# A change to a kernel

A Trainium2 kernel in raw Bass. Each change is traced through the code before it is run; then its result is given, and at the end why.

## The inputs

From the reference program:

~~~python
kernel_name = 'mk_flamingo_gated_d2_seqx_r8_d053f9'
~~~

The reference program's inputs, by name, type and shape:

~~~text
x: float32 [2, 512, 128]
ctx_1024: float32 [2, 77, 128]
g_xattn: float32 [2]
g_ffn: float32 [2]
L0_xattn_Wq: float32 [128, 512]
L0_xattn_Wkv: float32 [128, 1024]
L0_xattn_Wout: float32 [512, 128]
L0_xattn_gm: float32 [128]
L0_xattn_bm: float32 [128]
L0_xattn_gl: float32 [128]
L0_xattn_bl: float32 [128]
L0_ffn_w1: float32 [512, 128]
L0_ffn_conv_w: float32 [512, 1, 3]
L0_ffn_conv_b: float32 [512]
L0_ffn_w2: float32 [128, 512]
L1_xattn_Wq: float32 [128, 128]
L1_xattn_bq: float32 [128]
L1_xattn_Wk: float32 [128, 128]
L1_xattn_bk: float32 [128]
L1_xattn_Wv: float32 [128, 128]
L1_xattn_bv: float32 [128]
L1_xattn_Wo: float32 [128, 128]
L1_xattn_bo: float32 [128]
L1_ffn_gate_w: float32 [8, 128]
L1_ffn_wg: float32 [8, 64, 128]
L1_ffn_wu: float32 [8, 64, 128]
L1_ffn_wd: float32 [8, 128, 64]
L1_ffn_sg: float32 [64, 128]
L1_ffn_su: float32 [64, 128]
L1_ffn_sd: float32 [128, 64]
~~~

## The kernel

This version passes the check below. Parts that the changes do not touch are left out, as marked.

~~~python
from contextlib import ExitStack
import numpy as np
import concourse.bass as bass
from concourse import mybir
F32 = mybir.dt.float32
F32R = mybir.dt.float32r
BF16 = mybir.dt.bfloat16
U32 = mybir.dt.uint32
ALU = mybir.AluOpType
ACT = mybir.ActivationFunctionType
AX = mybir.AxisListType
P = 128
D = 128
B = 2
S = 512
C = 77
QT = S // P
NT = B * QT
H0, DH0 = 8, 64
IN0 = H0 * DH0
KEYS0 = S + C
KP = 5 * P
KEVEN = KEYS0 + 1
KA = 296
K0 = 512 - KA
HID = 512
HC = HID // P
H1, DH1 = 16, 8
HH = H1 // 2
E1, F1 = 8, 64
MH = E1 * F1
MT = MH + F1
EPS = 1e-5
MAGIC = float(1.5 * 2 ** 23)
SLOTS = 3
COLS = ["gl", "bl", "gm", "bm", "bq", "bqs", "bk", "bks", "bv", "gx0", "gx1", "gf0", "gf1"]
CONV_W = len(COLS)
CONV_B = CONV_W + 3 * HC
NCOL = CONV_B + HC + 1
K_ID, K_ONE, K_IOTA, K_MASK = 0, P, 2 * P, 2 * P + E1
K_CQ = K_MASK + H1
K_SQ = K_CQ + S
K_CK = K_SQ + S
K_SK = K_CK + C
NCONST = K_SK + C
def steps():
    def attention(b):
        out = []
        for h in range(H0):
            units = [("u", b, h, qt) for qt in range(QT)]
            out += units[:2]
            if h + 1 < H0:
                out += [("q", b, (h + 1) // 2)] * (h % 2) + [("k", b, h + 1)]
            if (b, h) == (0, 2):
                out += [("s", b)]
            out += units[2:3] + ([("o", b, h - 1)] if h else []) + units[3:]
        return out
    def begin(b):
        return [("x0", b)] + [("v", b, j) for j in range(3)] + [("q", b, 0), ("k", b, 0)]
    def rest(b):
        out = [("o", b, H0 - 1), ("-",), ("f1", b)] + [("f2", b, c) for c in range(HC)]
        out += [("f3", b, t) for t in range(QT)] + [("f4", b, t) for t in range(QT)]
        out += [("a3", b), ("a1", b), ("a2", b)]
        out += [("a4", b, t, h) for t in range(QT) for h in range(2)] + [("-",), ("-",)]
        out += [("a6", b), ("-",), ("m1", b), ("m3", b)]
        out += [("m2", b, t) for t in range(QT)] + [("m4", b, t) for t in range(QT)]
        return out
    def spread(few, many):
        out, done = [], 0
        for n, item in enumerate(many):
            out.append(item)
            until = (n + 1) * len(few) // len(many)
            out += few[done:until]
            done = until
        return out
    few = [item for item in rest(0) if item != ("-",)]
    return (begin(0) + attention(0) + begin(1) + spread(few, attention(1))
            + [("-",), ("-",)] + rest(1))
STEPS = steps()
AT = {item: n for n, item in enumerate(STEPS) if item != ("-",)}
REAL = [item for item in STEPS if item != ("-",)]
NTH = {item: n for n, item in enumerate(REAL)}
EAGER = ("q", "k", "v", "u", "o", "a4")
def upto(item):
    return sum(x[0] == item[0] for x in REAL[:NTH[item] + 1])
def mega_kernel(nc, x, ctx, ctxT, cols, wq, wk, wv, wout, w1T, w2T, l1w, bo, wgu, wdT, const, out):
    stack = ExitStack()
    with stack:
        def sb(name, shape, dt=F32):
            return stack.enter_context(nc.sbuf_tensor(name, shape, dt))
        def sem(name):
            return stack.enter_context(nc.semaphore(name))
        slots = [stack.enter_context(nc.psum_tensor(f"slot{i}", [P, 2 * 512], F32)) for i in range(SLOTS)]
        accs = [stack.enter_context(nc.psum_tensor(f"acc{i}", [P, 512], F32)) for i in range(2)]
        X = sb("X", [P, NT, D])
        CT = sb("CT", [C, B, D])
        CTT = sb("CTT", [P, B, C])
        COL = sb("COL", [P, NCOL])
        WQ = sb("WQ", [P, IN0])
        WK = sb("WK", [P, H0, P])
        WV = sb("WV", [P, IN0])
        WOUT = sb("WOUT", [P, H0, D])
# ... lines 103 to 105 left out
        BO = sb("BO", [1, D])
        WGU = sb("WGU", [P, 2 * MT + E1])
        WD = sb("WD", [P, 5, D])
        K = sb("K", [P, NCONST])
# ... lines 110 to 129 left out
        lg = sb("lg", [P, NT, E1])
        top = sb("top", [P, NT, 8])
        idx = sb("idx", [P, NT, 8], U32)
        idf = sb("idf", [P, NT, 8])
        rt = sb("rt", [P, NT, 4])
        hot = sb("hot", [P, NT, 2, E1])
        cwt = sb("cwt", [P, NT, E1])
        XN = sb("XN", [P, NT, D])
        CN = sb("CN", [C, B, D])
        LT = sb("LT", [P, B, KEVEN])
        XQT = X2T = X3T = LT[:, :, 0:S]
        Q = sb("Q", [P, 2, 2, S], F32R)
        KH = sb("KH", [P, 2, KEVEN], F32R)
        KL = sb("KL", [P, 2, KEVEN], F32R)
        V = sb("V", [P, 5, H0, 2, DH0], F32R)
        PR = sb("PR", [P, SLOTS, KP])
        PH = sb("PH", [P, 2, 5, 2 * P], F32R)
        PL = sb("PL", [P, 2, 5, 2 * P], F32R)
        OT = sb("OT", [P, 2, S])
# ... lines 149 to 152 left out
        YC = sb("YC", [P, HC, S])
        TH = sb("TH", [P, 2, S])
        QM = sb("QM", [P, 2, HID])
        QB = sb("QB", [P, 4, HID], BF16)
        QBT = sb("QBT", [P, 2, HID], BF16)
        RC = sb("RC", [P, 2, S])
        Q1 = sb("Q1", [P, S])
        K1 = sb("K1", [P, B, C])
        KBD = sb("KBD", [P, H1, C])
# ... lines 162 to 164 left out
        A1 = sb("A1", [P, QT, D])
        A1T = sb("A1T", [P, S])
        X3 = X1
        HB = TH
        SHT = sb("SHT", [P, QT, F1])
        HM = sb("HM", [P, QT, MT])
        HT = sb("HT", [P, 2, KP])
        Y = X
        names = ["x0", "x1", "ctx", "cols", "wq", "wk", "wv", "const", "wout", "ffn", "l1", "moe"]
        ld = {n: sem(f"ld_{n}") for n in names}
# ... lines 175 to 185 left out
        lt_ready = sem("lt_ready")
# ... lines 187 to 232 left out
        x3t_ready = sem("x3t_ready")
        logits_copied = sem("logits_copied")
        logits_ready = sem("logits_ready")
        exps_ready = sem("exps_ready")
        shared_tanh = sem("shared_tanh")
        shared_ready = sem("shared_ready")
        weights_ready = sem("weights_ready")
        gate_tanh = sem("gate_tanh")
        hid_ready = sem("hid_ready")
        hidw_ready = sem("hidw_ready")
        ht_ready = sem("ht_ready")
        ym_done = sem("ym_done")
        y_ready = sem("y_ready")
        block = stack.enter_context(nc.Block())
        heads_out = [item for item in REAL if item[0] == "o"]
        def value_chunks(j):
            return [(0, 2 * j, P), (1, 2 * j + 1, P)] if j < 2 else [(0, 4, C)]
        def last_read(item):
            n = upto(item)
            return {"u": (pt_ready, n), "x0": (lt_ready, 2 * n), "v": (v_ready, 2 * n - n // 3), "q": (q_ready, 2 * n), "k": (k_ready, n),
                    "s": (wmean_ready, n), "o": (o_added, QT * n), "f1": (xqt_ready, n), "f2": (conv_done, n),
                    "f3": (rounded, n), "f4": (x2_ready, n), "a3": (kv1_ready, n), "a1": (x2t_ready, n),
                    "a2": (q1_ready, n), "a4": (a1_ready, n), "a6": (x3_ready, n), "m1": (x3t_ready, n),
                    "m3": (shared_ready, n), "m2": (hid_ready, n), "m4": (y_ready, n)}[item[0]]
        def slot(item):
            return slots[NTH[item] % SLOTS]
        def col(name):
            return COL[:, COLS.index(name):COLS.index(name) + 1]
        def walk(first, second, third):
            for i in range(len(STEPS) + 2):
                stages = [(f, STEPS[i - k]) for k, f in enumerate((first, second, third))
                          if 0 <= i - k < len(STEPS) and STEPS[i - k] != ("-",)]
                if i < len(STEPS) and STEPS[i][0] not in EAGER and first is not None:
                    stages.reverse()
                for f, item in stages:
                    f(item)
        @block.sync
        def _(sp):
            xv = x.rearrange("(t p) d -> p t d", p=P)
            for b in range(B):
                sp.dma_start(X[:, b * QT:(b + 1) * QT, :], xv[:, b * QT:(b + 1) * QT, :]).then_inc(ld[f"x{b}"], 16)
            sp.dma_start(WV[:], wv).then_inc(ld["wv"], 16)
            sp.dma_start(WK[:], wk.rearrange("p (h c) -> p h c", h=H0)).then_inc(ld["wk"], 16)
            sp.dma_start(W2[:], w2T.rearrange("(c p) d -> p c d", p=P)).then_inc(ld["ffn"], 16)
            sp.dma_start(W1[:], w1T).then_inc(ld["ffn"], 16)
            sp.dma_start(WOUT[:], wout.rearrange("(h p) d -> p h d", p=P)).then_inc(ld["wout"], 16)
            sp.dma_start(L1W[:], l1w.rearrange("p (k d) -> p k d", d=D)).then_inc(ld["l1"], 16)
            sp.dma_start(BO[:], bo).then_inc(ld["l1"], 16)
            sp.dma_start(CTT[:], ctxT.rearrange("p (b c) -> p b c", b=B)).then_inc(ld["l1"], 16)
            sp.dma_start(WGU[:], wgu).then_inc(ld["moe"], 16)
            sp.dma_start(WD[:], wdT.rearrange("(c p) d -> p c d", p=P)).then_inc(ld["moe"], 16)
            ov = out.rearrange("(t p) d -> t p d", p=P)
            for t in range(NT):
                sp.wait_ge(y_ready, t + 1)
                sp.dma_start(ov[t], Y[:, t, :]).then_inc(stored, 16)
            sp.wait_ge(stored, 16 * NT)
        @block.gpsimd
        def _(pool):
            pool.memset(mhalf[:], -0.5).then_inc(pool_const, 1)
            pool.memset(LT[:, :, KEYS0:KEVEN], 0.0).then_inc(lt_pad, 1)
            pool.memset(PR[:], 0.0).then_inc(pad_ready, 1)
            pool.wait_ge(pool_const, 1)
            def rstd(n, b):
                r = slice(b * QT, (b + 1) * QT)
                pool.wait_ge(var_ready[n], b + 1)
                pool.tensor_tensor(vex[:, n, r], vex[:, n, r], mhalf[:, r], ALU.pow).then_inc(rstd_ready[n], 1)
            rstd(0, 0)
            pool.wait_ge(varc_ready, 1)
            pool.tensor_tensor(vec[:], vec[:], mhalf[0:C, 0:B], ALU.pow).then_inc(rstdc_ready, 1)
            rstd(0, 1)
            for item in REAL:
                if item[0] == "o" and item[2] == H0 - 1:
                    rstd(1, item[1])
                if item[0] == "f4" and item[2] == QT - 1:
                    rstd(2, item[1])
                if item[0] == "a6":
                    rstd(3, item[1])
                if item[0] == "m2":
                    _, b, t = item
                    m = b * QT + t
                    pool.wait_ge(weights_ready, b + 1)
                    pool.wait_ge(hid_ready, m + 1)
                    hm = HM[:, m % QT, 0:MH].rearrange("p (e f) -> p e f", e=E1)
                    pool.tensor_tensor(hm, hm, cwt[:, m, :].unsqueeze(2).broadcast_to([P, E1, F1]),
                                       ALU.mult).then_inc(hidw_ready, 1)
        @block.tensor
        def _(pe):
            def turn(dst, src, p=P):
                return pe.transpose(dst, src, ident[0:p, 0:p])
            def turn_tiles(W, b, n):
                for t in range(QT):
                    pe.wait_ge(xn_ready[n], b * QT + t + 1)
                    mm = turn(W[:, t * P:(t + 1) * P], XN[:, b * QT + t, :])
                return mm
            def front(item):
                kind, b = item[0], item[1]
                W = slot(item)
                if NTH[item] >= SLOTS:
                    pe.wait_ge(*last_read(REAL[NTH[item] - SLOTS]))
                if kind == "x0":
                    if b == 0:
                        pe.wait_ge(ld["const"], 16)
                    turn_tiles(W, b, 0)
                    pe.wait_ge(cn_ready, b + 1)
                    mm = turn(W[:, S:S + C], CN[:, b, :], C)
                elif kind == "v":
                    j = item[2]
                    pe.wait_ge(lt_ready, 2 * (b + 1))
                    pe.wait_ge(ld["wv"], 16)
                    for n, c, w in value_chunks(j):
                        mm = pe.matmul(W[0:w, n * 512:n * 512 + 512], LT[:, b, c * P:c * P + w], WV[:],
                                       start=True, stop=True)
                elif kind == "q":
                    hp = item[2]
                    pe.wait_ge(ld["wq"], 16)
                    mm = pe.matmul(W[:, 0:S], WQ[:, hp * P:(hp + 1) * P], LT[:, b, 0:S], start=True, stop=True)
                elif kind == "k":
                    h = item[2]
                    pe.wait_ge(ld["wk"], 16)
                    pe.wait_ge(lt_pad, 1)
                    pe.matmul(W[:, K0:512], WK[:, h, :], LT[:, b, 0:KA], start=True, stop=True)
                    mm = pe.matmul(W[:, 512:K0 + KEVEN], WK[:, h, :], LT[:, b, KA:KEVEN], start=True, stop=True)
                elif kind == "u":
                    _, b, h, qt = item
                    g = b * H0 + h
# ... lines 358 to 363 left out
                elif kind == "o":
                    n = upto(item)
                    pe.wait_ge(ot_ready, n)
                    pe.wait_ge(ld["wout"], 16)
                    for t in range(QT):
                        mm = pe.matmul(W[:, t * D:(t + 1) * D], OT[:, (n - 1) % 2, t * P:(t + 1) * P],
# ... lines 370 to 417 left out
                elif kind == "m3":
                    pe.wait_ge(x3t_ready, b + 1)
                    pe.wait_ge(ld["moe"], 32)
                    for t in range(QT):
                        mm = pe.matmul(W[:, t * 256:t * 256 + 2 * F1 + E1], X3T[:, b, t * P:(t + 1) * P],
                                       WGU[:, 2 * MH:], start=True, stop=True)
                elif kind == "m2":
                    t = item[2]
                    xt = X3T[:, b, t * P:(t + 1) * P]
                    pe.matmul(W[:, 0:MH], xt, WGU[:, 0:MH], start=True, stop=True)
                    mm = pe.matmul(W[:, MH:2 * MH], xt, WGU[:, MH:2 * MH], start=True, stop=True)
                elif kind == "m4":
                    m = b * QT + item[2]
                    pe.wait_ge(hidw_ready, m + 1)
                    pe.wait_ge(shared_ready, b + 1)
                    for c in range(HC):
                        turn(W[:, c * P:(c + 1) * P], HM[:, m % QT, c * P:(c + 1) * P])
                    mm = turn(W[0:F1, 512:512 + P], HM[:, m % QT, MH:MT])
                mm.then_inc(front_done, 1)
            def back(item):
                kind, b = item[0], item[1]
                W = slot(item)
# ... lines 440 to 495 left out
                    pe.wait_ge(pt1_ready, n)
                    for e in range(HH):
                        he = h * HH + e
                        mm = pe.matmul(slot(item)[:, e * (DH1 + 1):(e + 1) * (DH1 + 1)],
                                       PT1[:, (n - 1) % 2, e * P:(e + 1) * P], V1[:, b, he, :], start=True, stop=True)
                    mm.then_inc(pv1_done, 1)
            walk(front, back, tail)
        @block.scalar
        def _(act):
            act.dma_start(K[:], const).then_inc(ld["const"], 16)
            act.dma_start(COL[:], cols).then_inc(ld["cols"], 16)
            act.dma_start(CT[:], ctx.rearrange("(b c) d -> c b d", b=B)).then_inc(ld["ctx"], 16)
            act.dma_start(WQ[:], wq).then_inc(ld["wq"], 16)
            act.wait_ge(ld["cols"], 16)
            act.activation(tg[:], COL[:, COLS.index("gx0"):COLS.index("gx0") + 4], ACT.Tanh).then_inc(gates_ready, 1)
            def first(item):
                kind, b = item[0], item[1]
                W, n = slot(item), upto(item)
                if kind == "u":
# ... lines 515 to 517 left out
                    if n > SLOTS:
                        act.wait_ge(prob_turned, n - SLOTS)
                    s, qt = (n - 1) % SLOTS, item[3]
                    act.activation(PR[:, s, 0:KEYS0], W[:, K0:K0 + KEYS0], ACT.Exp, bias=nm0[:, s:s + 1],
                                   accum_out=sum0[:, b, item[2], qt:qt + 1]).then_inc(prob_ready, 1)
                    return
                if kind in ("o", "s", "a2", "a3"):
# ... lines 525 to 593 left out
            def second(item):
# ... lines 595 to 609 left out
                elif kind == "a4":
# ... lines 611 to 613 left out
                    act.activation(PT1[:, (n - 1) % 2, :], W[0:C, :], ACT.Copy).then_inc(pt1_ready, 1)
            def third(item):
                if item[0] == "u" and item[3] == QT - 1:
                    n = upto(item) // QT
                    act.wait_ge(pv_done, 2 * n)
                    if n > 2:
                        act.wait_ge(front_done, NTH[heads_out[n - 3]] + 1)
                    act.activation(OT[:, (n - 1) % 2, :], accs[(n - 1) % 2][:, :], ACT.Copy).then_inc(ot_ready, 1)
            walk(first, second, third)
        @block.vector
        def _(dve):
            steps_done = [0]
            def link(ins):
                steps_done[0] += 1
                ins.then_inc(dve_step, 1)
                dve.wait_ge(dve_step, steps_done[0])
            def link_all(instructions):
                for ins in instructions:
                    steps_done[0] += 1
                    ins.then_inc(dve_step, 1)
                dve.wait_ge(dve_step, steps_done[0])
            def stats(n, src, m):
                link(dve.bn_stats(bnx[:, n, m, :], src[:, m, :]))
                return dve.bn_aggr(mvx[:, n, m, :], bnx[:, n, m, :])
            def all_stats(n, src, b):
                tiles = range(b * QT, (b + 1) * QT)
                link_all([dve.bn_stats(bnx[:, n, m, :], src[:, m, :]) for m in tiles])
                link_all([dve.bn_aggr(mvx[:, n, m, :], bnx[:, n, m, :]) for m in tiles])
            def variance(n, b, twice=False):
                r = slice(b * QT, (b + 1) * QT)
                s1, s2 = (1.0 + EPS, EPS * EPS) if twice else (1.0, EPS)
                dve.tensor_scalar(vex[:, n, r], mvx[:, n, r, 1], s1, s2, ALU.mult, ALU.add).then_inc(var_ready[n], 1)
            def normalise(n, src, m, out, signal):
                return dve.tensor_scalar(out, src[:, m, :], mvx[:, n, m, 0:1], vex[:, n, m:m + 1],
                                         ALU.subtract, ALU.mult).then_inc(signal, 1)
# ... lines 649 to 667 left out
            def first(item):
# ... lines 669 to 715 left out
                elif kind == "s":
# ... lines 717 to 724 left out
                    dve.tensor_scalar(W1Q[:], W1[:], -1.0, None, ALU.max).then_inc(w1q_ready, 1)
                    dve.tensor_scalar(W2Q[:], w2f, -1.0, None, ALU.max).then_inc(w2q_ready, 1)
                    dve.tensor_scalar(cw[:], COL[:, CONV_W:CONV_W + 3 * HC], ws[:, 1, 0:1], None,
                                      ALU.mult).then_inc(conv_scaled, 1)
                    dve.wait_ge(gates_ready, 1)
                    link(dve.tensor_tensor(g2[:], tg[:, 2:3], ws[:, 1, 1:2], ALU.mult))
                elif kind == "f2":
# ... lines 732 to 736 left out
                    dve.scalar_tensor_tensor(out=y[:, 0:S - 1], in0=W[:, 1:S], scalar=cw[:, 3 * c + 2:3 * c + 3],
                                             in1=y[:, 0:S - 1], op0=ALU.mult, op1=ALU.add).then_inc(conv_done, 1)
                elif kind == "f3":
                    m = b * QT + item[2]
                    a = aq2[:, m, :]
                    link(dve.tensor_reduce(a[:, 0:1], W[:, 0:HID], AX.X, ALU.max, apply_absolute_value=True))
                    link(dve.tensor_scalar(a[:, 0:1], a[:, 0:1], 0.5, 1e-5, ALU.mult, ALU.max))
                    link(dve.reciprocal(a[:, 1:2], a[:, 0:1]))
                    dve.tensor_scalar(a[:, 2:3], a[:, 1:2], 127.0 / 2, None, ALU.mult).then_inc(scale_ready, 1)
                    link(dve.tensor_scalar(a[:, 3:4], a[:, 0:1], 1.0 / 127, g2[:, 0:1], ALU.mult, ALU.mult))
                elif kind == "a3":
                    link(dve.tensor_copy(V1[:, b, :, 0:DH1],
                                         W[0:C, 512:512 + D].rearrange("p (h d) -> p h d", h=H1)))
                    link(dve.memset(V1[:, b, :, DH1:DH1 + 1], 1.0))
                    link_all([dve.scalar_tensor_tensor(out=RC[:, k, 0:C], in0=W[:, k * P:k * P + C],
                                                       scalar=col(("bk", "bks")[k]), in1=K[:, o:o + C],
                                                       op0=ALU.add, op1=ALU.mult) for k, o in enumerate((K_CK, K_SK))])
                    link(dve.tensor_tensor(K1[:, b, :], RC[:, 0, 0:C], RC[:, 1, 0:C], ALU.add))
# ... lines 755 to 757 left out
                elif kind == "a2":
                    link_all([dve.scalar_tensor_tensor(out=RC[:, k, :], in0=W[:, k * S:(k + 1) * S],
                                                       scalar=col(("bq", "bqs")[k]), in1=K[:, o:o + S],
                                                       op0=ALU.add, op1=ALU.mult) for k, o in enumerate((K_CQ, K_SQ))])
                    dve.tensor_tensor(Q1[:, :], RC[:, 0, :], RC[:, 1, :], ALU.add).then_inc(q1_ready, 1)
                elif kind == "a4":
                    w = W[:, :].rearrange("p (k c) -> p k c", k=2)[:, :, 0:4 * C].rearrange("p k (h c) -> p k h c", c=C)
# ... lines 765 to 769 left out
                    dve.tensor_tensor(S1[:, s, :].rearrange("p (k h c) -> p k h c", k=2, c=C), w,
                                      mx.unsqueeze(3).broadcast_to([P, 2, 4, C]), ALU.subtract).then_inc(shifted, 1)
                elif kind == "m3":
                    wv = W[:, :].rearrange("p (t c) -> p t c", t=QT)
                    dve.tensor_copy(lg[:, r, :], wv[:, :, 2 * F1:2 * F1 + E1]).then_inc(logits_copied, 1)
                    dve.wait_ge(logits_copied, n)
                    link_all([dve.max(top[:, m, :], lg[:, m, :]) for m in range(b * QT, (b + 1) * QT)])
                    link_all([dve.max_index(idx[:, m, :], top[:, m, :], lg[:, m, :])
                              for m in range(b * QT, (b + 1) * QT)])
                    dve.tensor_tensor(lg[:, r, :], lg[:, r, :], top[:, r, 0:1].broadcast_to([P, QT, E1]),
                                      ALU.subtract).then_inc(logits_ready, 1)
                    link(dve.tensor_copy(idf[:, r, 0:2], idx[:, r, 0:2]))
                    iota = K[:, K_IOTA:K_IOTA + E1].unsqueeze(1).broadcast_to([P, QT, E1])
                    link_all([dve.tensor_tensor(hot[:, r, k, :], iota, idf[:, r, k:k + 1].broadcast_to([P, QT, E1]),
                                                ALU.is_equal) for k in range(2)])
                    link(dve.tensor_tensor(hot[:, r, 0, :], hot[:, r, 0, :], hot[:, r, 1, :], ALU.add))
                    dve.wait_ge(shared_tanh, n)
                    sh = HM[:, :, MH:MT]
                    link(dve.scalar_tensor_tensor(out=sh, in0=SHT[:], scalar=1.0, in1=wv[:, :, 0:F1],
                                                  op0=ALU.add, op1=ALU.mult))
                    link(dve.scalar_tensor_tensor(out=sh, in0=sh, scalar=0.5, in1=wv[:, :, F1:2 * F1],
                                                  op0=ALU.mult, op1=ALU.mult))
                    dve.wait_ge(exps_ready, n)
                    link(dve.tensor_reduce(rt[:, r, 0], lg[:, r, :], AX.X, ALU.add))
                    link(dve.reciprocal(rt[:, r, 1], rt[:, r, 0]))
                    link(dve.scalar_tensor_tensor(out=cwt[:, r, :], in0=lg[:, r, :], scalar=0.5, in1=hot[:, r, 0, :],
                                                  op0=ALU.mult, op1=ALU.mult))
                    dve.tensor_tensor(cwt[:, r, :], cwt[:, r, :], rt[:, r, 1:2].broadcast_to([P, QT, E1]),
                                      ALU.mult).then_inc(weights_ready, 1)
                    dve.wait_ge(weights_ready, n)
                    dve.sem_inc(shared_ready, 1)
                elif kind == "m2":
                    m = b * QT + item[2]
                    dve.wait_ge(gate_tanh, n)
                    link(dve.scalar_tensor_tensor(out=HM[:, m % QT, 0:MH], in0=HB[:, (n - 1) % 2, :], scalar=1.0,
                                                  in1=W[:, 0:MH], op0=ALU.add, op1=ALU.mult))
                    dve.tensor_tensor(HM[:, m % QT, 0:MH], HM[:, m % QT, 0:MH], W[:, MH:2 * MH], ALU.mult).then_inc(hid_ready, 1)
            def second(item):
                kind, b = item[0], item[1]
                W, n = slot(item), upto(item)
                if kind == "x0" and b == 0:
                    dve.wait_ge(rstd_ready[0], 2)
                    for m in range(QT, NT):
                        normalise(0, X, m, XN[:, m, :], xn_ready[0])
                    dve.wait_ge(ld["const"], 16)
                    dve.tensor_copy(identb[:], ident).then_inc(identb_ready, 1)
                elif kind == "k" and n == 3:
                    dve.wait_ge(ld["ffn"], 32)
                    dve.tensor_reduce(ws[:, 0, 0:1], W1[:], AX.X, ALU.add,
                                      apply_absolute_value=True).then_inc(wsum_ready, 1)
# ... lines 820 to 827 left out
                elif kind == "f2":
                    c = item[2]
                    dve.wait_ge(tanh_done, n)
                    dve.scalar_tensor_tensor(out=YC[:, c, :], in0=TH[:, (n - 1) % 2, :], scalar=1.0,
                                             in1=YC[:, c, :], op0=ALU.add, op1=ALU.mult).then_inc(silu_ready, 1)
                elif kind == "f3":
                    dve.wait_ge(rounded, n)
# ... lines 835 to 838 left out
                elif kind == "f4":
                    m = b * QT + item[2]
                    dve.wait_ge(f_done, n)
                    dve.scalar_tensor_tensor(out=X2[:, m, :], in0=W[:, 512:512 + D], scalar=aq2[:, m, 3:4],
                                             in1=X1[:, m, :], op0=ALU.mult, op1=ALU.add).then_inc(x2_ready, 1)
                    dve.wait_ge(x2_ready, n)
                    link(stats(2, X2, m))
                    if item[2] == QT - 1:
                        variance(2, b)
                elif kind == "a6":
                    r = slice(b * QT, (b + 1) * QT)
                    dve.wait_ge(ya_done, n)
                    dve.scalar_tensor_tensor(out=X3[:, r, :], in0=W[:, 512:1024].rearrange("p (t d) -> p t d", t=QT),
                                             scalar=tg[:, 1:2], in1=X2[:, r, :], op0=ALU.mult,
                                             op1=ALU.add).then_inc(x3_ready, 1)
                    dve.wait_ge(x3_ready, n)
                    all_stats(3, X3, b)
                    variance(3, b)
                elif kind == "m4":
                    m = b * QT + item[2]
                    dve.wait_ge(ym_done, n)
                    dve.scalar_tensor_tensor(out=Y[:, m, :], in0=W[:, 640:640 + D], scalar=tg[:, 3:4],
                                             in1=X3[:, m, :], op0=ALU.mult, op1=ALU.add).then_inc(y_ready, 1)
            def third(item):
                kind, b = item[0], item[1]
                n = upto(item)
# ... lines 865 to 892 left out
                                      o[:, :, 0:DH1], rec.unsqueeze(2).broadcast_to([P, HH, DH1]),
                                      ALU.mult).then_inc(a1_ready, 1)
                elif kind == "a6":
                    dve.wait_ge(rstd_ready[3], b + 1)
                    for m in tiles:
                        normalise(3, X3, m, XN[:, m, :], xn_ready[3])
            walk(first, second, third)
def constants():
    k = np.zeros((P, NCONST), np.float32)
    k[:, K_ID:K_ID + P] = np.eye(P)
    k[:, K_ONE:K_ONE + P] = 1.0
    k[:, K_IOTA:K_IOTA + E1] = np.arange(E1)
    k[:, K_MASK:K_MASK + H1] = np.arange(P)[:, None] // DH1 == np.arange(H1)[None]
    inv_freq = (1.0 / 10000.0 ** (np.arange(0, DH1, 2, dtype=np.float32) / np.float32(DH1))).astype(np.float32)
    half = DH1 // 2
    row = np.arange(P) % DH1
    sign = np.where(row < half, -1.0, 1.0).astype(np.float32)[:, None]
    for n, cos, sin in ((S, K_CQ, K_SQ), (C, K_CK, K_SK)):
        t = np.arange(n, dtype=np.float32) / np.float32(n)
        angle = ((np.float32(10.0) * t)[None, :] * inv_freq[row % half][:, None]).astype(np.float32)
        k[:, cos:cos + n] = np.cos(angle)
        k[:, sin:sin + n] = np.sin(angle) * sign
    return k
def kernel(**inputs):
# ... lines 917 to 925 left out
    cols = np.concatenate([
        np.stack([row[n] for n in COLS], 1),
        a["L0_ffn_conv_w"].reshape(HC, P, 3).transpose(1, 0, 2).reshape(P, 3 * HC),
        a["L0_ffn_conv_b"].reshape(HC, P).T,
        np.full((P, 1), MAGIC, np.float32)], 1)
# ... lines 931 to 950 left out
    args = [nc.dram_tensor(n, v.shape, mybir.dt.from_np(v.dtype), kind="ExternalInput").ap()
            for n, v in arrays.items()]
    args.append(nc.dram_tensor("out_0", (NT * P, D), F32, kind="ExternalOutput").ap())
# ... lines 954 to 957 left out
~~~

## The check

Each version is built for the chip and then run in the instruction-level simulator with its race detector on. The run must end, and the outputs must be finite and agree with the reference within bounds. A version can fail by a data race, a semaphore race, a deadlock, NaN or inf, wrong values, a read of memory that it has not written, or a refusal by the build. The simulator fills memory that was never written with NaN and refuses most reads of bytes that still belong to an earlier tile.

## Change 1, to the kernel above

~~~diff
--- before.py
+++ after.py
@@ -43,46 +43,183 @@
 K_CK = K_SQ + S
 K_SK = K_CK + C
 NCONST = K_SK + C
-def steps():
-    def attention(b):
-        out = []
+def items():
+    out = []
+    for b in range(B):
+        out += [("x0", b), ("q", b, 0), ("k", b, 0)] + [("v", b, j) for j in range(3)]
         for h in range(H0):
-            units = [("u", b, h, qt) for qt in range(QT)]
-            out += units[:2]
             if h + 1 < H0:
                 out += [("q", b, (h + 1) // 2)] * (h % 2) + [("k", b, h + 1)]
-            if (b, h) == (0, 2):
-                out += [("s", b)]
-            out += units[2:3] + ([("o", b, h - 1)] if h else []) + units[3:]
-        return out
-    def begin(b):
-        return [("x0", b)] + [("v", b, j) for j in range(3)] + [("q", b, 0), ("k", b, 0)]
-    def rest(b):
-        out = [("o", b, H0 - 1), ("-",), ("f1", b)] + [("f2", b, c) for c in range(HC)]
+            out += [("u", b, h, qt) for qt in range(QT)] + [("o", b, h)]
+        if b == 0:
+            out += [("s", b)]
+        out += [("f1", b)] + [("f2", b, c) for c in range(HC)]
         out += [("f3", b, t) for t in range(QT)] + [("f4", b, t) for t in range(QT)]
-        out += [("a3", b), ("a1", b), ("a2", b)]
-        out += [("a4", b, t, h) for t in range(QT) for h in range(2)] + [("-",), ("-",)]
-        out += [("a6", b), ("-",), ("m1", b), ("m3", b)]
-        out += [("m2", b, t) for t in range(QT)] + [("m4", b, t) for t in range(QT)]
-        return out
-    def spread(few, many):
-        out, done = [], 0
-        for n, item in enumerate(many):
-            out.append(item)
-            until = (n + 1) * len(few) // len(many)
-            out += few[done:until]
-            done = until
-        return out
-    few = [item for item in rest(0) if item != ("-",)]
-    return (begin(0) + attention(0) + begin(1) + spread(few, attention(1))
-            + [("-",), ("-",)] + rest(1))
-STEPS = steps()
-AT = {item: n for n, item in enumerate(STEPS) if item != ("-",)}
-REAL = [item for item in STEPS if item != ("-",)]
-NTH = {item: n for n, item in enumerate(REAL)}
-EAGER = ("q", "k", "v", "u", "o", "a4")
+        out += [("a3", b), ("a1", b), ("a2", b)] + [("a4", b, t, h) for t in range(QT) for h in range(2)]
+        out += [("a6", b), ("m1", b), ("m3", b)] + [("m2", b, t) for t in range(QT)]
+        out += [("m4", b, t) for t in range(QT)]
+    return out
+ITEMS = items()
+KINDS = {kind: [x for x in ITEMS if x[0] == kind] for kind in dict(x[:1] * 2 for x in ITEMS)}
+PLACE = {x: KINDS[x[0]].index(x) + 1 for x in ITEMS}
+ENGINE = {"F": "PE", "B": "PE", "T": "PE", "A": "ACT", "D": "DVE", "P": "POOL"}
 def upto(item):
-    return sum(x[0] == item[0] for x in REAL[:NTH[item] + 1])
+    return PLACE[item]
+LAST={"x0":"A1","v":"D1","q":"D1","k":"D1","u":"D2","o":"D1","s":"D1","f1":"A1","f2":"D1","f3":"A1","f4":"D2","a3":"D1","a1":"A1","a2":"D1","a4":"D3","a6":"D2","m1":"A1","m3":"D2","m2":"D1","m4":"D2"}
+def deps(x):
+    k,b=x[0],x[1]; n=PLACE[x]
+    def nth(kind,m): return KINDS[kind][m-1]
+    S={}
+    if k=="x0":
+        S["F"]=(1.0,[(("x0",0),"D2")] if b else [])
+        S["A1"]=(1.0,["F"])
+        if b==0: S["D2"]=(1.6,["F"])
+    elif k=="v":
+        S["F"]=(1.9 if x[2]<2 else .95,[(("x0",b),"A1")])
+        S["A1"]=(1.15 if x[2]<2 else .6,["F"]+([(("u",0,7,3),"T")] if b else []))
+        S["D1"]=(1.4 if x[2]<2 else .7,["A1"])
+    elif k=="q":
+        S["F"]=(.95,[(("x0",b),"A1")])
+        S["A1"]=(1.05,["F"]+([(nth("u",8*(n-2)),"B")] if n>2 else []))
+        S["D1"]=(1.3,["A1"])
+    elif k=="k":
+        S["F"]=(1.3,[(("x0",b),"A1")])
+        S["A1"]=(.7,["F"]+([(nth("u",4*(n-2)),"B")] if n>2 else []))
+        S["D1"]=(.75,["A1"])
+        if n==3: S["D2"]=(1.3,[])
+    elif k=="u":
+        _,b,h,qt=x; g=b*8+h
+        S["F"]=(.6,[(("q",b,h//2),"D1"),(("k",b,h),"D1")])
+        S["D1"]=(.70,["F"]+([(nth("u",n-3),"A1")] if n>3 else []))
+        S["A1"]=(.75,["D1"]+([(nth("u",n-3),"B")] if n>3 else []))
+        S["B"]=(.7,["A1"])
+        S["A2"]=(.6,["B"]+([(nth("u",2*((n-1)//2-1)),"T")] if n>4 else []))
+        S["D2"]=(.75,["A2"])
+        if qt%2:
+            p=["D2",(("v",b,2),"D1")]
+            if qt==1 and g>=2: p.append((nth("u",4*(g-1)),"A3"))
+            S["T"]=(1.3,p)
+        if qt==3:
+            S["A3"]=(.6,["T"]+([(nth("o",n//4-2),"F")] if n//4>2 else []))
+    elif k=="o":
+        S["F"]=(1.3,[(("u",b,x[2],3),"A3")])
+        S["D1"]=(1.6 if x[2]<7 else 3.0,["F"])
+        if x[2]==7:
+            S["P"]=(1.0,["D1"]); S["D3"]=(4.3,["P"])
+    elif k=="s":
+        S["F"]=(.3,[(("k",0,2),"D2")]); S["D1"]=(3.2,["F"])
+    elif k=="f1":
+        S["F"]=(.7,[(("o",b,7),"D3")]); S["A1"]=(.5,["F",(("k",b,7),"F"),(("q",b,3),"F"),(("v",b,2),"F")])
+    elif k=="f2":
+        S["F"]=(1.1,[(("f1",b),"A1"),(("s",0),"D1")])
+        S["A1"]=(.7,["F"]+([(("f3",0,3),"F")] if b else []))
+        S["D1"]=(1.5,["A1"]+([(("m2",0,3),"D1")] if b else []))
+        S["A2"]=(.55,["D1"]+([(nth("f2",n-2),"D2")] if n>2 else []))
+        S["D2"]=(.65,["A2"])
+    elif k=="f3":
+        S["F"]=(.7,[(("f2",b,3),"D2")]); S["D1"]=(1.4,["F"]); S["A1"]=(.7,["D1"]+([(nth("f3",n-2),"D2")] if n>2 else []))
+        S["D2"]=(.4,["A1"]+([(nth("f4",n-4),"A1")] if n>4 else []))
+    elif k=="f4":
+        S["F"]=(.4,[(("f3",b,x[2]),"D2")]); S["A1"]=(.5,["F"]+([(nth("f4",n-2),"B")] if n>2 else []))
+        S["B"]=(.4,["A1"]); S["D2"]=(1.0,["B"])
+        if x[2]==3:
+            S["P"]=(1.0,["D2"]); S["D3"]=(1.1,["P"])
+    elif k=="a3":
+        S["F"]=(1.2,[]); S["D1"]=(3.3,["F"]+([(("a4",0,3,1),"F")] if b else []))
+    elif k=="a1":
+        S["F"]=(.7,[(("f4",b,3),"D3"),(("f2",b,3),"F")]); S["A1"]=(.5,["F"])
+    elif k=="a2":
+        S["F"]=(2.2,[(("a1",b),"A1")]); S["D1"]=(2.3,["F"]+([(("a4",0,3,1),"F")] if b else []))
+    elif k=="a4":
+        S["F"]=(1.5,[(("a2",b),"D1"),(("a3",b),"D1")]); S["D1"]=(1.6,["F"]+([(nth("a4",n-3),"B")] if n>3 else []))
+        S["A1"]=(.65,["D1"]); S["B"]=(1.1,["A1"]); S["A2"]=(.95,["B"]+([(nth("a4",n-2),"T")] if n>2 else []))
+        S["T"]=(2.5,["A2"]); S["D3"]=(.5,["T"]+([(("a6",0),"F")] if b else []))
+    elif k=="a6":
+        S["F"]=(.7,[(("a4",b,3,1),"D3")]); S["A1"]=(.6,["F"]); S["B"]=(2.2,["A1"]); S["D2"]=(2.2,["B"]); S["P"]=(1.,["D2"]); S["D3"]=(1.1,["P"])
+    elif k=="m1":
+        S["F"]=(.7,[(("a6",b),"D3")]); S["A1"]=(.5,["F",(("a2",b),"F")])
+    elif k=="m3":
+        S["F"]=(1.5,[(("m1",b),"A1")]); S["D1"]=(1.3,["F"]); S["A1"]=(.5,["D1"]); S["D2"]=(2.7,["A1"]+([(("m4",0,3),"F")] if b else []))
+    elif k=="m2":
+        S["F"]=(2.2,[(("m1",b),"A1")]); S["A1"]=(.5,["F"]+([(nth("m2",n-2),"D1")] if n>2 else [])); S["D1"]=(1.35,["A1"]+([(nth("m4",n-4),"F")] if n>4 else []))
+        S["P"]=(1.05,["D1",(("m3",b),"D2")])
+    elif k=="m4":
+        S["F"]=(.7,[(("m2",b,x[2]),"P"),(("m3",b),"D2")]); S["A1"]=(.65+.3,["F"]+([(nth("m4",n-2),"B")] if n>2 else []))
+        S["B"]=(1.2,["A1"]); S["D2"]=(.35,["B"])
+    return S
+def build():
+    table, before = {}, {}
+    for x in ITEMS:
+        for st, (cost, preds) in deps(x).items():
+            table[x, st] = [cost, [p if isinstance(p, tuple) else (x, p) for p in preds]]
+            if (x[0], st) in before:
+                table[x, st][1].append((before[x[0], st], st))
+            before[x[0], st] = x
+    return table
+T=build()
+SUCC={t:[] for t in T}
+for t,(c,p) in T.items():
+    for q in p:
+        assert q in T,(t,q)
+        SUCC[q].append(t)
+def tail_len():
+    memo={}
+    def f(t):
+        if t in memo: return memo[t]
+        memo[t]=T[t][0]+.15+max([f(s) for s in SUCC[t]],default=0)
+        return memo[t]
+    for t in T: f(t)
+    return memo
+CP=tail_len()
+SEM=.15
+WIN=.1
+def schedule(prio, slots=3, reserve=None):
+    left={t:len(p) for t,(c,p) in T.items()}
+    ready={e:[] for e in("PE","ACT","DVE","POOL")}
+    free={e:0.0 for e in ready}
+    slot_free=[0.0]*slots; slot_of={}; occupied=[None]*slots
+    fin={}
+    rt={t:0.0 for t in T}
+    avail={e:set() for e in ready}
+    for t in T:
+        if left[t]==0: avail[ENGINE[t[1][0]]].add(t)
+    order={e:[] for e in ready}
+    n=0
+    while n<len(T):
+        best=None
+        for e,av in avail.items():
+            if not av: continue
+            fs=min([s for i,s in enumerate(slot_free) if occupied[i] is None],default=None)
+            cand=[]
+            for t in av:
+                s=max(free[e],rt[t])
+                if t[1]=="F":
+                    if fs is None: continue
+                    s=max(s,fs)
+                cand.append((s,t))
+            if not cand: continue
+            m=min(s for s,_ in cand)
+            s,t=max((c for c in cand if c[0]<=m+WIN),key=lambda c:prio[c[1]])
+            if best is None or s<best[0]: best=(s,e,t)
+        if best is None: return 1e9,None,None
+        s,e,t=best
+        x,st=t
+        if st=="F":
+            i=min((i for i in range(slots) if occupied[i] is None),key=lambda i:slot_free[i])
+            occupied[i]=x; slot_of[x]=i
+        f=s+T[t][0]; fin[t]=f; free[e]=f; avail[e].discard(t); order[e].append(t); n+=1
+        if st==LAST[x[0]]:
+            i=slot_of[x]; occupied[i]=None; slot_free[i]=f+SEM
+        for q in SUCC[t]:
+            left[q]-=1
+            r=f+(0.07 if ENGINE[q[1][0]]==e else SEM)
+            rt[q]=max(rt[q],r)
+            if left[q]==0: avail[ENGINE[q[1][0]]].add(q)
+    return max(fin.values()),order,(slot_of,fin)
+MAKESPAN, ORDER, (SLOT_OF, _) = schedule(CP)
+REAL = [x for x, st in ORDER["PE"] if st == "F"]
+NTH = {x: n for n, x in enumerate(REAL)}
+HAD = {x: next((y for y in reversed(REAL[:n]) if SLOT_OF[y] == SLOT_OF[x]), None) for n, x in enumerate(REAL)}
 def mega_kernel(nc, x, ctx, ctxT, cols, wq, wk, wv, wout, w1T, w2T, l1w, bo, wgu, wdT, const, out):
     stack = ExitStack()
     with stack:
@@ -244,7 +381,7 @@
         ym_done = sem("ym_done")
         y_ready = sem("y_ready")
         block = stack.enter_context(nc.Block())
-        heads_out = [item for item in REAL if item[0] == "o"]
+        heads_out = KINDS["o"]
         def value_chunks(j):
             return [(0, 2 * j, P), (1, 2 * j + 1, P)] if j < 2 else [(0, 4, C)]
         def last_read(item):
@@ -255,17 +392,12 @@
                     "a2": (q1_ready, n), "a4": (a1_ready, n), "a6": (x3_ready, n), "m1": (x3t_ready, n),
                     "m3": (shared_ready, n), "m2": (hid_ready, n), "m4": (y_ready, n)}[item[0]]
         def slot(item):
-            return slots[NTH[item] % SLOTS]
+            return slots[SLOT_OF[item]]
         def col(name):
             return COL[:, COLS.index(name):COLS.index(name) + 1]
-        def walk(first, second, third):
-            for i in range(len(STEPS) + 2):
-                stages = [(f, STEPS[i - k]) for k, f in enumerate((first, second, third))
-                          if 0 <= i - k < len(STEPS) and STEPS[i - k] != ("-",)]
-                if i < len(STEPS) and STEPS[i][0] not in EAGER and first is not None:
-                    stages.reverse()
-                for f, item in stages:
-                    f(item)
+        def walk(engine, stages):
+            for item, stage in ORDER[engine]:
+                stages[stage](item)
         @block.sync
         def _(sp):
             xv = x.rearrange("(t p) d -> p t d", p=P)
@@ -300,14 +432,10 @@
             pool.wait_ge(varc_ready, 1)
             pool.tensor_tensor(vec[:], vec[:], mhalf[0:C, 0:B], ALU.pow).then_inc(rstdc_ready, 1)
             rstd(0, 1)
-            for item in REAL:
-                if item[0] == "o" and item[2] == H0 - 1:
-                    rstd(1, item[1])
-                if item[0] == "f4" and item[2] == QT - 1:
-                    rstd(2, item[1])
-                if item[0] == "a6":
-                    rstd(3, item[1])
-                if item[0] == "m2":
+            def stage(item):
+                if item[0] in ("o", "f4", "a6"):
+                    rstd({"o": 1, "f4": 2, "a6": 3}[item[0]], item[1])
+                else:
                     _, b, t = item
                     m = b * QT + t
                     pool.wait_ge(weights_ready, b + 1)
@@ -315,6 +443,7 @@
                     hm = HM[:, m % QT, 0:MH].rearrange("p (e f) -> p e f", e=E1)
                     pool.tensor_tensor(hm, hm, cwt[:, m, :].unsqueeze(2).broadcast_to([P, E1, F1]),
                                        ALU.mult).then_inc(hidw_ready, 1)
+            walk("POOL", {"P": stage})
         @block.tensor
         def _(pe):
             def turn(dst, src, p=P):
@@ -327,8 +456,8 @@
             def front(item):
                 kind, b = item[0], item[1]
                 W = slot(item)
-                if NTH[item] >= SLOTS:
-                    pe.wait_ge(*last_read(REAL[NTH[item] - SLOTS]))
+                if HAD[item] is not None:
+                    pe.wait_ge(*last_read(HAD[item]))
                 if kind == "x0":
                     if b == 0:
                         pe.wait_ge(ld["const"], 16)
@@ -344,10 +473,12 @@
                                        start=True, stop=True)
                 elif kind == "q":
                     hp = item[2]
+                    pe.wait_ge(lt_ready, 2 * (b + 1))
                     pe.wait_ge(ld["wq"], 16)
                     mm = pe.matmul(W[:, 0:S], WQ[:, hp * P:(hp + 1) * P], LT[:, b, 0:S], start=True, stop=True)
                 elif kind == "k":
                     h = item[2]
+                    pe.wait_ge(lt_ready, 2 * (b + 1))
                     pe.wait_ge(ld["wk"], 16)
                     pe.wait_ge(lt_pad, 1)
                     pe.matmul(W[:, K0:512], WK[:, h, :], LT[:, b, 0:KA], start=True, stop=True)
@@ -499,7 +630,7 @@
                         mm = pe.matmul(slot(item)[:, e * (DH1 + 1):(e + 1) * (DH1 + 1)],
                                        PT1[:, (n - 1) % 2, e * P:(e + 1) * P], V1[:, b, he, :], start=True, stop=True)
                     mm.then_inc(pv1_done, 1)
-            walk(front, back, tail)
+            walk("PE", {"F": front, "B": back, "T": tail})
         @block.scalar
         def _(act):
             act.dma_start(K[:], const).then_inc(ld["const"], 16)
@@ -619,7 +750,7 @@
                     if n > 2:
                         act.wait_ge(front_done, NTH[heads_out[n - 3]] + 1)
                     act.activation(OT[:, (n - 1) % 2, :], accs[(n - 1) % 2][:, :], ACT.Copy).then_inc(ot_ready, 1)
-            walk(first, second, third)
+            walk("ACT", {"A1": first, "A2": second, "A3": third})
         @block.vector
         def _(dve):
             steps_done = [0]
@@ -745,6 +876,8 @@
                     dve.tensor_scalar(a[:, 2:3], a[:, 1:2], 127.0 / 2, None, ALU.mult).then_inc(scale_ready, 1)
                     link(dve.tensor_scalar(a[:, 3:4], a[:, 0:1], 1.0 / 127, g2[:, 0:1], ALU.mult, ALU.mult))
                 elif kind == "a3":
+                    dve.wait_ge(ld["cols"], 16)
+                    dve.wait_ge(ld["const"], 16)
                     link(dve.tensor_copy(V1[:, b, :, 0:DH1],
                                          W[0:C, 512:512 + D].rearrange("p (h d) -> p h d", h=H1)))
                     link(dve.memset(V1[:, b, :, DH1:DH1 + 1], 1.0))
@@ -778,26 +911,6 @@
                               for m in range(b * QT, (b + 1) * QT)])
                     dve.tensor_tensor(lg[:, r, :], lg[:, r, :], top[:, r, 0:1].broadcast_to([P, QT, E1]),
                                       ALU.subtract).then_inc(logits_ready, 1)
-                    link(dve.tensor_copy(idf[:, r, 0:2], idx[:, r, 0:2]))
-                    iota = K[:, K_IOTA:K_IOTA + E1].unsqueeze(1).broadcast_to([P, QT, E1])
-                    link_all([dve.tensor_tensor(hot[:, r, k, :], iota, idf[:, r, k:k + 1].broadcast_to([P, QT, E1]),
-                                                ALU.is_equal) for k in range(2)])
-                    link(dve.tensor_tensor(hot[:, r, 0, :], hot[:, r, 0, :], hot[:, r, 1, :], ALU.add))
-                    dve.wait_ge(shared_tanh, n)
-                    sh = HM[:, :, MH:MT]
-                    link(dve.scalar_tensor_tensor(out=sh, in0=SHT[:], scalar=1.0, in1=wv[:, :, 0:F1],
-                                                  op0=ALU.add, op1=ALU.mult))
-                    link(dve.scalar_tensor_tensor(out=sh, in0=sh, scalar=0.5, in1=wv[:, :, F1:2 * F1],
-                                                  op0=ALU.mult, op1=ALU.mult))
-                    dve.wait_ge(exps_ready, n)
-                    link(dve.tensor_reduce(rt[:, r, 0], lg[:, r, :], AX.X, ALU.add))
-                    link(dve.reciprocal(rt[:, r, 1], rt[:, r, 0]))
-                    link(dve.scalar_tensor_tensor(out=cwt[:, r, :], in0=lg[:, r, :], scalar=0.5, in1=hot[:, r, 0, :],
-                                                  op0=ALU.mult, op1=ALU.mult))
-                    dve.tensor_tensor(cwt[:, r, :], cwt[:, r, :], rt[:, r, 1:2].broadcast_to([P, QT, E1]),
-                                      ALU.mult).then_inc(weights_ready, 1)
-                    dve.wait_ge(weights_ready, n)
-                    dve.sem_inc(shared_ready, 1)
                 elif kind == "m2":
                     m = b * QT + item[2]
                     dve.wait_ge(gate_tanh, n)
@@ -845,6 +958,29 @@
                     link(stats(2, X2, m))
                     if item[2] == QT - 1:
                         variance(2, b)
+                elif kind == "m3":
+                    r = slice(b * QT, (b + 1) * QT)
+                    wv = W[:, :].rearrange("p (t c) -> p t c", t=QT)
+                    link(dve.tensor_copy(idf[:, r, 0:2], idx[:, r, 0:2]))
+                    iota = K[:, K_IOTA:K_IOTA + E1].unsqueeze(1).broadcast_to([P, QT, E1])
+                    link_all([dve.tensor_tensor(hot[:, r, k, :], iota, idf[:, r, k:k + 1].broadcast_to([P, QT, E1]),
+                                                ALU.is_equal) for k in range(2)])
+                    link(dve.tensor_tensor(hot[:, r, 0, :], hot[:, r, 0, :], hot[:, r, 1, :], ALU.add))
+                    dve.wait_ge(shared_tanh, n)
+                    sh = HM[:, :, MH:MT]
+                    link(dve.scalar_tensor_tensor(out=sh, in0=SHT[:], scalar=1.0, in1=wv[:, :, 0:F1],
+                                                  op0=ALU.add, op1=ALU.mult))
+                    link(dve.scalar_tensor_tensor(out=sh, in0=sh, scalar=0.5, in1=wv[:, :, F1:2 * F1],
+                                                  op0=ALU.mult, op1=ALU.mult))
+                    dve.wait_ge(exps_ready, n)
+                    link(dve.tensor_reduce(rt[:, r, 0], lg[:, r, :], AX.X, ALU.add))
+                    link(dve.reciprocal(rt[:, r, 1], rt[:, r, 0]))
+                    link(dve.scalar_tensor_tensor(out=cwt[:, r, :], in0=lg[:, r, :], scalar=0.5, in1=hot[:, r, 0, :],
+                                                  op0=ALU.mult, op1=ALU.mult))
+                    dve.tensor_tensor(cwt[:, r, :], cwt[:, r, :], rt[:, r, 1:2].broadcast_to([P, QT, E1]),
+                                      ALU.mult).then_inc(weights_ready, 1)
+                    dve.wait_ge(weights_ready, n)
+                    dve.sem_inc(shared_ready, 1)
                 elif kind == "a6":
                     r = slice(b * QT, (b + 1) * QT)
                     dve.wait_ge(ya_done, n)
@@ -896,7 +1032,7 @@
                     dve.wait_ge(rstd_ready[3], b + 1)
                     for m in tiles:
                         normalise(3, X3, m, XN[:, m, :], xn_ready[3])
-            walk(first, second, third)
+            walk("DVE", {"D1": first, "D2": second, "D3": third})
 def constants():
     k = np.zeros((P, NCONST), np.float32)
     k[:, K_ID:K_ID + P] = np.eye(P)
~~~

### Trace

1. The diff, in order.
- `steps()`, `STEPS`, `AT`, `EAGER` become `items()`, `KINDS`, `PLACE`, a table `deps`, and a list scheduler giving `ORDER`, `SLOT_OF`, `REAL`, `NTH`, `HAD`.
- `heads_out` is `KINDS["o"]`; `slot` uses `SLOT_OF`; `walk` follows `ORDER[engine]`.
- The Pool loop becomes `stage`, dispatched as "P".
- The PE front waits on `last_read(HAD[item])`. `q` and `k` gain `lt_ready` waits.
- The four walks get stage names.
- DVE `a3` gains `cols` and `const` waits.
- DVE `m3` is split between `first` and `second`. `lg`, `idf`, `hot`, `HM`, `rt`, `cwt` and the slot are touched.

2. Counts. Waits use `upto(item)`, now `PLACE`. Does issue order within a kind match PLACE? `table[x, st][1].append((before[x[0], st], st))` chains each stage of a kind in ITEMS order, so the n-th increment belongs to item n. `front_done` counts all fronts; `REAL` is the PE's "F" order and `NTH` its index, so `NTH+1` is right. `heads_out[n - 3]` indexes heads in the same order. Closed.

3. Slots. The scheduler frees a slot at `LAST`, and `HAD` names the previous occupant of the same slot. x0 ends at A1 with `lt_ready` 2n, u at D2 with `pt_ready` n, a4 at D3 with `a1_ready` n, and m3 at D2 with `shared_ready`, whose increment moved with the block. Each PE front waits for the real last reader, so a wrong time estimate cannot break this.

4. First trips by hand. At 0 the PE takes x0(0), since its path is longest. At 1.0 only a3(0) can start, in slot 1. DVE takes k number 3's D2 at 0, then x0(0) D2 at 1.3 to 2.9, then a3(0) D1. At 2.2, WIN admits q and k, ready at 2.3, and their longer paths win over a3(1). So a3 D1 precedes every q, k or u D1 on DVE. Who has loaded COL and K by then? The new `dve.wait_ge(ld["cols"], 16)` and `ld["const"]` close that. `q` could now come before `v`; the added `pe.wait_ge(lt_ready, 2 * (b + 1))` closes it.

5. Can the scheduler run out of slots and return `1e9,None,None`, making the unpacking fail? A k front holding a slot waits in A1 for u number 4(n-2), stage B. That u's F has k's A1 as a successor. CP(u F) exceeds .75+.85+.9+.85 plus CP(k A1), while CP(k F) is 1.45 plus it, so the u is taken first when both are available. The same holds for q against u 8(n-2), and v(1) against the last u. The successor F at +0.07 lies inside `WIN=.1`. a3(1) can hold one slot until a4(0,3,1) F, leaving two. No certain dead end follows, but the full list was not walked to its end, so a residue remains.

6. Runtime deadlock. Orders come from one simulated timeline respecting `deps`. Printed waits match edges: m3 D2 needs A1, Pool m2 needs m3 D2, m4 F needs both. Early `k` D2 waits only on loads from sync. No printed wait lacks a producer before it.

7. The m3 split. D1 ends with `logits_ready`; D2 begins with `idf` from `idx`, written under `link_all` in D1. Does exp overwrite `lg` while D2 reads it? `dve.wait_ge(exps_ready, n)` stands before the reduce. `wv` is read after `shared_tanh`, and `wv` and `r` are redefined. The slot stays held until `shared_ready`. Closed.

8. WAR on HM without a semaphore. D2 of m3(1) overwrites the shared part, and m2(1,t) D1 overwrites `HM[:, m % QT, 0:MH]`, while m4(0,t) reads them on PE. Printed waits are `shared_tanh`/`gate_tanh`; neither names m4. The protection is PE order: m4(0) F before m3(1) or m2(1) F. f2's D1 for b=1 has edge `(("m2",0,3),"D1")`, so all m2(0) come before f2(1) D1, which precedes f3, f4, a4 and a6 of batch 1 and then m1(1). The m4(0) items have that whole stretch to run; their order is probable and not forced by an edge.

9. TH and HB share bytes. f2(1) D1 after m2(0,3) D1 on DVE, then `conv_done` before ACT's tanh, orders them. f2(0) is ahead of m2(0) by data. Closed.

10. LT reuse. f1(b) A1 overwrites LT. Its front depends on o(b,7) D3, hence on all units of b, whose fronts need q and k; values are needed by T. `front_done` at f1's place covers the earlier LT readers. a1 and m1 follow f2 and a2 by data likewise.

11. YC. f2(1) A1 writes YC, read by f3(0) fronts. The edge `(("f3",0,3),"F")` orders only the model; the code relies on f3(0,3) F preceding f2(1,0) F. f1(0) leads through m2(0,3) D1 into f2(1), a path of some 45 plus all of rest(1), longer than the 32 or so units' path of attention(1). Batch 0's rest therefore outranks attention(1) and runs first. Probable close.

12. a3(1) F may sit early, before a4(0), so its `front_done` no longer covers a4(0)'s reads of KBD. D1 of a3(1) is placed after a4(0,3,1) F. At that moment a4(0,3,1) D1 is ready too, with the longer path (through a6, m2(0,3) and f2(1)), so DVE takes it first and its wait on that front covers the write. The KBD lines and DVE's a4 wait are left out.

13. A1 and Q1 for batch 1: a2(1) and a4(1) follow f2(1), which follows m2(0,3), which follows a6(0) and a4(0). Data and queue order cover them.

14. Removed names: no printed line uses STEPS, AT or EAGER any more. Parts of first, second, third, front, back and tail are left out, so their waits on Q, KH, V, PH and QB cannot be checked.

15. Weighing. No fault is certain. Possible ones rank as a race at a3(1)/KBD, HM or YC if the computed order is unfavourable, then a scheduler dead end. The riskiest access is a3(1) D1's write while a4(0) reads; DVE's earlier a4(0,3,1) D1 in `ORDER` closes it. The forecast is that the version passes, with a data race as main alternative.

Verdict before the run: it passes the check (chance of passing: 64 in 100).

### Result

The version failed with a data race.

~~~text
RaceCondition: Single-core race (core 0)
READ(WGU) without proper synchronization with prior op WRITE(WGU) that updates ld_moe to 16, but this READ only waited on ld_moe >= 0. The prior op is SDMA packets on HWDGE queue of SP (qSPDynamicHW) engines 0,1,2,3,4,5,6,7,8,9,10,11,12,13,14,15 (#10 on engine 0).
Prior Instruction I-62 :  SP DMACopy out=[dt.float32@WGU_set:[[1160, 128], [1, 1160]]] in=[dt.float32@in_wgu_set:[[1160, 128], [1, 1160]]] queue=qSPDynamicHW mode=Copy oob_is_err=True cce_op=AluOpType.bypass single_packet=False ant_dge_precooked=True  update:S[ld_moe]+=16
Current Instruction I-2064 :  PE Matmult wait:S[x3t_ready]>=1 out=[dt.float32@slot1_set:[[1024, 128], [1, 512]]] in=[dt.float32@WGU_set:[[1160, 128], [1, 512]], dt.float32@LT_set:[[1180, 128], [1, 128]]] start_tensor_calc=True stop_tensor_calc=True tile_size=(128, 128) tile_position=(0, 0) 
~~~

## Trying a fix

The message names a PE matmul reading WGU in its first 512 columns with LT into slot1. That is the gate matmul of `m2`, after x3t_ready 1, so batch 0. Its wait on ld_moe is 0, and the unordered write is SP's load of WGU. `m2` prints no load wait; only `m3` has `pe.wait_ge(ld["moe"], 32)`, and the old list put `m3` first. In `deps` both fronts need only `m1`'s A1, and f2's edge to `(("m2",0,3),"D1")` gives `m2` the long path through batch 1, so `schedule(CP)` can issue it first. A repair must put the wait before `m2`'s own reads. `m4` follows `m3`'s D2, so WD stays covered.

~~~diff
--- before.py
+++ after.py
@@ -556,4 +556,5 @@
                     t = item[2]
                     xt = X3T[:, b, t * P:(t + 1) * P]
+                    pe.wait_ge(ld["moe"], 32)
                     pe.matmul(W[:, 0:MH], xt, WGU[:, 0:MH], start=True, stop=True)
                     mm = pe.matmul(W[:, MH:2 * MH], xt, WGU[:, MH:2 * MH], start=True, stop=True)
~~~

Both loads on `ld["moe"]` add 16, so 32 means WGU and WD have landed before either `m2` matmul. Sync issues them before its first wait on `y_ready`, so no deadlock arises, and the computed order is unchanged. The risk is a later fault hidden by this one: the reuse of HM, YC or KBD between batches rests on queue order, and left-out lines may hold another load wait that belongs to one kind. A pass is likelier. Chance of passing: 73 in 100.

The patched version failed with a data race.

~~~text
RaceCondition: Single-core race (core 0)
WRITE(LT) without proper synchronization with prior op READ(LT) which is PE instruction #1525, but this WRITE is only synchronized with PE instructions through #1523.
Prior Instruction I-2482 :  PE Matmult out=[dt.float32@slot2_set+512:[[1024, 128], [1, 512]]] in=[dt.float32@WGU_set+512:[[1160, 128], [1, 512]], dt.float32@LT_set+590:[[1180, 128], [1, 128]]] start_tensor_calc=True stop_tensor_calc=True tile_size=(128, 128) tile_position=(0, 0)  update:S[front_done]++1
Current Instruction I-3327 : ACT Activation wait:S[front_done]>=174 out=[dt.float32@LT_set+590:[[1180, 128], [1, 512]]] in=[dt.float32@slot1_set:[[1024, 128], [1, 512]], 0, 1, 0] func=ActivationFunctionType.Copy  update:S[x3t_ready]++1
~~~

### A second try, on top of the first

The first cause held, and the load race is gone; a second missing wait of `m2` now shows. Offset 590 is KEVEN, so batch 1. PE #1525, which increments front_done, is the second matmul of `m2` (1,0); ACT's write, which increments x3t_ready, is `m1`'s copy into X3T. It waits for front_done 174 and is thereby ordered after PE through #1523, just before `m2`'s pair. `m2` prints no wait on `x3t_ready`: formerly `m3`'s wait covered it. For batch 0 slot1 happened to be reused from `m1`, so `last_read(HAD[item])` supplied x3t_ready 1; in batch 1 slot2 supplies none. The edge on `m1`'s A1 orders only the model. A repair must put `m3`'s count, b + 1, before `m2`'s reads.

~~~diff
--- before.py
+++ after.py
@@ -556,4 +556,5 @@
                     t = item[2]
                     xt = X3T[:, b, t * P:(t + 1) * P]
+                    pe.wait_ge(x3t_ready, b + 1)
                     pe.wait_ge(ld["moe"], 32)
                     pe.matmul(W[:, 0:MH], xt, WGU[:, 0:MH], start=True, stop=True)
~~~

`m1`'s copy raises `x3t_ready` once per batch, so b + 1 makes every `m2` matmul read the finished tile. The `m1` front precedes `m2` in the PE order through the edge on A1, and the copy needs only fronts up to `m1`'s, so no cycle arises. What remains is the last stretch of batch 1: HM and SHT reused from batch 0 by queue order, and left-out waits. A pass is likely. Chance of passing: 81 in 100.

The patched version passed the check.

The passing run confirms both added waits, the first being followed by the second race and then by a pass; the patched version was not run on a chip. The patch cures both faults and keeps the computed order. It gives up only `m2` fronts starting ahead of the loads or of `m1`'s copy. The load wait could also stand in `m1`'s front, which precedes `m2` on PE; the `x3t_ready` wait could not.

## Why change 1 failed

By the Trainium skill's DMA page, only the full completion count says that data has landed. A read on another engine must come after a wait that shows its writer complete, in its own stage or earlier in its engine's order. The old `rest` placed m3 before every m2 of its batch, so m3's two waits protected m2 through PE order.

On a chip both reads are unordered too. The load is issued at the start and has probably landed, so its harm depends on timing.

The trace in hindsight. Step 6 stopped short. Its "Printed waits match edges" holds for the waits that it lists, but it tested waits against producers for deadlock, and did not ask the reverse: whether each `deps` edge and each load has a wait in the code. The edge `S["F"]=(2.2,[(("m1",b),"A1")])` had no wait in the m2 front, and DMA loads do not appear in `deps` at all. Step 15's "No fault is certain" rests on that gap and is false: neither race at m2's reads, of WGU or of X3T, was on its list.

Step 4 asked the right question for COL, K and LT, where the diff added waits, but stopped at q, k and a3. Comparing m3's front with m2's, both printed, would have shown the two waits that m2 borrowed.

The races named as possible at HM, YC and KBD were not reported. The repair does not touch them, and the patched version passed the check, so the simulator raised none there.

To carry over. When a fixed issue order is replaced by a computed one, list for every stage each semaphore it needs, DMA loads included, and find the wait in that stage itself, or in one that the edges force to come earlier on the same engine. A wait held by a sibling item that no edge puts first, or inherited from slot reuse, protects only while that order happens to hold.
